# A change to a kernel

A Trainium2 kernel in Tile for eight cores. Each change is traced through the code before it is run; then its result is given, and at the end why.

## The inputs

From the reference program:

~~~python
kernel_name = 'mk_xattn_seq_d2_seqx_r4_44d6f7'
~~~

The reference program's inputs, by name, type and shape, before any split over the cores:

~~~text
x: bfloat16 [2, 512, 320]
ctx_768: bfloat16 [2, 1024, 192]
L0_xattn_Wq: bfloat16 [320, 320]
L0_xattn_Wk: bfloat16 [192, 320]
L0_xattn_Wv: bfloat16 [192, 320]
L0_xattn_Wq_ca: bfloat16 [4, 320]
L0_xattn_Wk_ca: bfloat16 [192, 320]
L0_xattn_Wv_ca: bfloat16 [192, 320]
L0_xattn_Wout: bfloat16 [320, 320]
L0_xattn_b_out: bfloat16 [320]
L1_xattn_n1_g: bfloat16 [320]
L1_xattn_n1_b: bfloat16 [320]
L1_xattn_q1: bfloat16 [320, 320]
L1_xattn_k1: bfloat16 [320, 320]
L1_xattn_v1: bfloat16 [320, 320]
L1_xattn_o1_w: bfloat16 [320, 320]
L1_xattn_o1_b: bfloat16 [320]
L1_xattn_n2_g: bfloat16 [320]
L1_xattn_n2_b: bfloat16 [320]
L1_xattn_q2: bfloat16 [320, 320]
L1_xattn_k2: bfloat16 [192, 320]
L1_xattn_v2: bfloat16 [192, 320]
L1_xattn_o2_w: bfloat16 [320, 320]
L1_xattn_o2_b: bfloat16 [320]
L1_xattn_n3_g: bfloat16 [320]
L1_xattn_n3_b: bfloat16 [320]
L1_xattn_ff_w1: bfloat16 [320, 2560]
L1_xattn_ff_b1: bfloat16 [2560]
L1_xattn_ff_w2: bfloat16 [1280, 320]
L1_xattn_ff_b2: bfloat16 [320]
~~~

## The kernel

This version passes the check below.

~~~python
import numpy as np
import ml_dtypes
from concourse import bass, mybir
from concourse.kernels.custom_comms.operand import DstId, remote_transfer
from concourse.libnrt import (
    PhysicalAddress,
    get_dma_mask_from_physical,
    logical_to_physical_core_id,
)
BF = mybir.dt.bfloat16
F32 = mybir.dt.float32
ACT = mybir.ActivationFunctionType
ALU = mybir.AluOpType
POOL = mybir.EngineType.Pool
EPS = 1e-5
CW = 51
def input_shard_spec():
    return {}
def _phys(node4):
    return [logical_to_physical_core_id(lg, node4, trn_type="TRN2") for lg in range(128)]
def _bf(a):
    return np.ascontiguousarray(np.asarray(a, np.float32).astype(ml_dtypes.bfloat16))
def _ap(base, *dims):
    return bass.AP(base.tensor, base.offset, [base.ap[0], *[list(d) for d in dims]])
def kernel(tc, ins, outs):
    nc = tc.nc
    out = outs[0]
    V, A, PE, G, SP = nc.vector, nc.scalar, nc.tensor, nc.gpsimd, nc.sync
    I = {k: v for k, v in ins.items()}
    W0 = lambda n: I["L0_xattn_" + n]
    W1 = lambda n: I["L1_xattn_" + n]
    idx = np.linspace(0, 191, 512).astype(np.int64)
    gat = np.zeros((4, CW, 128), np.float32)
    for q in range(4):
        for r in range(128):
            gat[q, idx[128 * q + r] - 47 * q, r] = 1.0
    msk = np.zeros((128, 4), np.float32)
    for p in range(128):
        msk[p, (p // 16) % 4] = 1.0
    c_gat = nc.inline_tensor(_bf(gat.reshape(4 * CW, 128)), "c_gat")
    c_id = nc.inline_tensor(_bf(np.eye(128)), "c_id")
    msk2 = np.zeros((128, 6), np.float32)
    msk2[:, 0:4] = msk
    for p in range(80):
        msk2[p, 4 + p // 40] = 1.0
    c_msk = nc.inline_tensor(_bf(msk2), "c_msk")
    pid = SP.partition_id()
    batch = pid // 4
    quad = pid % 4
    from contextlib import ExitStack
    with ExitStack() as st:
        wp = st.enter_context(tc.sbuf_pool(name="wp", bufs=1))
        kp = st.enter_context(tc.sbuf_pool(name="kp", bufs=2))
        pp = st.enter_context(tc.sbuf_pool(name="pp", bufs=4))
        psS = st.enter_context(tc.psum_pool(name="psS", bufs=2))
        psO = st.enter_context(tc.psum_pool(name="psO", bufs=2))
        psM = st.enter_context(tc.psum_pool(name="psM", bufs=2))
        def wt(name, shape, dt=BF):
            return wp.tile(shape, dt, name=name)
        xf = I["x"][:].flatten_outer_dims()
        cf = I["ctx_768"][:].flatten_outer_dims()
        ident = wt("ident", [128, 128])
        A.dma_start(out=ident[:], in_=c_id[:, :])
        apid = A.partition_id()
        aquad = apid % 4
        xb = wt("xb", [128, 4, 320])
        SP.dma_start(out=xb[:], in_=xf[bass.ds(batch * 512, 512), :].rearrange("(c p) d -> p c d", p=128))
        ctx = wt("ctx", [128, 8, 192])
        SP.dma_start(out=ctx[:], in_=cf[bass.ds(batch * 1024, 1024), :].rearrange("(p c) d -> p c d", p=128))
        cat = wt("cat", [4, CW])
        SP.dma_start(out=cat[:], in_=cf[bass.ds(batch * 1024 + 1020, 4), bass.ds(quad * 47, CW)])
        wqca = wt("wqca", [4, 320])
        A.dma_start(out=wqca[:], in_=W0("Wq_ca")[:])
        mask = wt("mask", [128, 6])
        A.dma_start(out=mask[:], in_=c_msk[:, :])
        def slc(name, src, p, k):
            t = wt(name, [p, k, 80])
            A.dma_start(out=t[:], in_=src[:, bass.ds(aquad * 80, 80)].rearrange("(c p) n -> p c n", p=p))
            return t
        wks = slc("wks", W0("Wk"), 96, 2)
        wqs = slc("wqs", W0("Wq"), 80, 4)
        wvs = slc("wvs", W0("Wv"), 96, 2)
        wkp = wt("wkp", [96, 2, 2, 64])
        wqp = wt("wqp", [80, 4, 2, 64])
        G.memset(wkp[:], 0.0)
        G.memset(wqp[:], 0.0)
        def ld192(eng, name, src, pad=0):
            t = wt(name, [96, 2, 320 + pad])
            eng.dma_start(out=t[:, :, 0:320], in_=src[:].rearrange("(c p) n -> p c n", p=96))
            return t
        def ld320(eng, name, src, n=320, pad=0):
            t = wt(name, [128, 3, n + pad])
            eng.dma_start(out=t[:, 0:2, 0:n], in_=src[0:256, :].rearrange("(c p) n -> p c n", p=128))
            eng.dma_start(out=t[0:64, 2, 0:n], in_=src[256:320, :])
            return t
        def ldrow(eng, name, src, n=320):
            t = wt(name, [1, n])
            eng.dma_start(out=t[:], in_=src[:].unsqueeze(0))
            return t
        wq = ld320(SP, "wq", W0("Wq"))
        wkca = ld192(SP, "wkca", W0("Wk_ca"))
        wvca = ld192(SP, "wvca", W0("Wv_ca"))
        wout = ld320(SP, "wout", W0("Wout"))
        gt = wt("gt", [CW, 128])
        SP.dma_start(out=gt[:], in_=c_gat[bass.ds(quad * CW, CW), :])
        b_out = ldrow(SP, "b_out", W0("b_out"))
        xr = wt("xr", [64, 2, 320])
        SP.dma_start(out=xr[:], in_=xf[bass.ds(pid * 128, 128), :].rearrange("(h p) d -> p h d", p=64))
        ctxo = wt("ctxo", [128, 2, 192])
        SP.dma_start(out=ctxo[:], in_=cf[bass.ds(batch * 1024 + quad * 256, 256), :].rearrange("(p c) d -> p c d", p=128))
        k2 = ld192(SP, "k2", W1("k2"), 64)
        v2 = ld192(SP, "v2", W1("v2"))
        lnv = wt("lnv", [6, 320])
        for i, n in enumerate(("n1_g", "n1_b", "n2_g", "n2_b", "n3_g", "n3_b")):
            SP.dma_start(out=lnv[i : i + 1, :], in_=W1(n)[:].unsqueeze(0))
        k1 = ld320(SP, "k1", W1("k1"), pad=64)
        v1 = ld320(SP, "v1", W1("v1"))
        q1 = ld320(SP, "q1", W1("q1"), pad=64)
        o1 = ld320(SP, "o1", W1("o1_w"))
        o1b = ldrow(SP, "o1b", W1("o1_b"))
        q2 = ld320(SP, "q2", W1("q2"), pad=64)
        o2 = ld320(SP, "o2", W1("o2_w"))
        o2b = ldrow(SP, "o2b", W1("o2_b"))
        w1 = ld320(SP, "w1", W1("ff_w1"), 2560)
        SP.dma_start(out=w1[64:65, 2, :], in_=W1("ff_b1")[:].unsqueeze(0))
        w2 = wt("w2", [128, 10, 320])
        SP.dma_start(out=w2[:], in_=W1("ff_w2")[:].rearrange("(c p) n -> p c n", p=128))
        fb2 = ldrow(SP, "fb2", W1("ff_b2"))
        def dup_tail(w):
            kn = w.shape[1]
            if kn == 2:
                G.tensor_copy(out=w[:, :, 320:384], in_=w[:, :, 256:320])
            else:
                G.tensor_copy(out=w[:, 0:2, 320:384], in_=w[:, 0:2, 256:320])
                G.tensor_copy(out=w[0:64, 2, 320:384], in_=w[0:64, 2, 256:320])
        ones = wt("ones", [1, 64])
        G.memset(ones[:], 1.0)
        rall = wt("rall", [128, 64], F32)
        G.memset(rall[:], 1.0)
        nhalf = wt("nhalf", [64, 1], F32)
        G.memset(nhalf[:], -0.5)
        v0a = wt("v0a", [128, 8, 2, 41])
        G.memset(v0a[:, :, :, 40:41], 1.0)
        v2o = wt("v2o", [128, 2, 10, 33])
        G.memset(v2o[:, :, :, 32:33], 1.0)
        k2o = wt("k2o", [128, 3, 256])
        xa = wt("xa", [128, 4, 8, 41])
        G.memset(xa[:, :, :, 40:41], 1.0)
        cva = wt("cva", [4, 8, 41])
        G.memset(cva[:, :, 40:41], 1.0)
        vs = [wt("vs%d" % h, [64, 10, 33]) for h in range(2)]
        ks = [wt("ks%d" % h, [128, 64, 3]) for h in range(2)]
        hT = [[wt("hT%d_%d" % (s, h), [128, 3, 64]) for h in range(2)] for s in range(3)]
        for h in range(2):
            G.memset(vs[h][:, :, 32:33], 1.0)
            G.memset(hT[2][h][64:65, 2, :], 1.0)
        ypay = [wt("ypay%d" % h, [64, 324]) for h in range(2)]
        for h in range(2):
            G.memset(ypay[h][:, 320:324], 0.0)
        kall = [wt("kall%d" % h, [128, 4, 192]) for h in range(2)]
        vall = [wt("vall%d" % h, [128, 2, 330]) for h in range(2)]
        orv = [wt("orv%d" % h, [64, 4, 80]) for h in range(2)]
        k2r = wt("k2r", [128, 4, 768])
        v2r = wt("v2r", [128, 4, 660])
        ybuf = wt("ybuf", [128, 8, 324])
        G.memset(ybuf[:], 0.0)
        cc = st.enter_context(
            tc.collective(
                replica_groups=[list(range(8))],
                shared_outs=[t[:] for t in (*kall, *vall, *orv, k2r, v2r, ybuf)],
                sems=8,
            )
        )
        same = _phys(0) == _phys(1)
        narm = 128 if same else 512
        def peers(arm, dests, per):
            ph = _phys(arm.node_id_4 & 1)
            lg = arm.logical % 128
            base = lg - lg % 8
            me = ph[lg]
            taken, res = 0, []
            for d in dests:
                pd = ph[base + d]
                free = get_dma_mask_from_physical(me, pd) & ~taken
                es = [e for e in range(16) if free >> e & 1][:per]
                assert len(es) == per
                m = sum(1 << e for e in es)
                taken |= m
                res.append((DstId(rid=arm.pa.rid, pnc=PhysicalAddress.from_phys(pd).pnc), m))
            return res
        passed = cc.remote_sem_update_broadcast(cc.sems[4]).ins
        def flat(t):
            return t.rearrange("p a b -> p (a b)") if len(t.shape) == 3 else t
        def send_group(sem, per, build, acquire):
            for arm in tc.SwitchCoreId([POOL], n=narm):
                r = arm.logical % 8
                tr = []
                lo = r - r % 4
                for d, (dst, m) in enumerate(peers(arm, range(lo, lo + 4), 4)):
                    es = [e for e in range(16) if m >> e & 1]
                    pieces = build(r % 4, d)
                    n = 4 // len(pieces)
                    for i, (src, to) in enumerate(pieces):
                        mk = sum(1 << e for e in es[n * i : n * i + n])
                        tr.append(remote_transfer(dst_ids=[dst], dma_engine_mask=mk, remote_sem=cc.sems[sem].sem,
                                                  src=src, dst=to))
                cc.remote_dma_fused(tr)
            cc.wait_inc(cc.sems[sem], 16, acquire=acquire)
        def send_kv(h):
            def build(r, d):
                hb = 64 * (r % 2)
                return [(flat(ks[h][:]), kall[h][:, r, :]), (flat(vs[h][:]), vall[h][hb : hb + 64, r // 2, :])]
            send_group(h, 2, build, [kall[h][:], vall[h][:]])
        def send_o(h):
            def build(r, d):
                return [(on0[h][64 * (d % 2) : 64 * (d % 2) + 64, d // 2, :], orv[h][:, r, :])]
            send_group(5 + h, 4, build, [orv[h][:]])
        def send_k2():
            def build(r, d):
                return [(flat(k2o[:]), k2r[:, r, :]), (v2o[:].rearrange("p c t d -> p (c t d)"), v2r[:, r, :])]
            send_group(7, 2, build, [k2r[:], v2r[:]])
        def send_y(h):
            for arm in tc.SwitchCoreId([POOL], n=narm):
                r = arm.logical % 8
                [(dst, m)] = peers(arm, [0], 8)
                cc.remote_dma_fused([
                    remote_transfer(dst_ids=[dst], dma_engine_mask=m, remote_sem=cc.sems[2 + h].sem,
                                    src=ypay[h][:], dst=ybuf[64 * h : 64 * h + 64, r, :])
                ])
                if r == 0:
                    cc.wait_inc(cc.sems[2 + h], 64, acquire=[ybuf[:]])
        def M(shape, dt=F32, name="M"):
            return psM.tile(shape, dt, name="M")
        def dup(base, n, step=160, cnt=64):
            return _ap(base, (step, 2), (1, cnt))
        def mm(o, l, r, start, stop, **kw):
            return PE.matmul(o, lhsT=l, rhs=r, start=start, stop=stop, **kw)
        nl = [0]
        def rcp(src, p):
            n = int(np.prod(src.shape[1:]))
            r = rall[0:p, nl[0] : nl[0] + n]
            nl[0] += n
            if len(src.shape) == 3:
                r = r.rearrange("p (a b) -> p a b", a=src.shape[1])
            V.reciprocal(out=r, in_=src)
            return r
        KC = ((0, 128), (1, 128), (2, 64))
        def bd(name, ps, n):
            t = wt(name, [80, 4, 2, n])
            for i in range(2):
                V.tensor_scalar(out=t[:, :, i, :], in0=ps, scalar1=mask[0:80, 4 + i : 5 + i], scalar2=None, op0=ALU.mult)
            return t
        V.tensor_copy(out=wkp[:, :, :, 0:40], in_=wks[:].rearrange("p c (h d) -> p c h d", h=2))
        V.tensor_copy(out=wqp[:, :, :, 0:40], in_=wqs[:].rearrange("p c (h d) -> p c h d", h=2))
        xbT = wt("xbT", [80, 4, 512])
        for t in range(4):
            ps = M([80, 512], BF)
            for c in range(4):
                PE.transpose(ps[:, c * 128 : (c + 1) * 128], xb[:, c, 80 * t : 80 * t + 80], ident[:])
            if t % 2 == 0:
                A.copy(out=xbT[:, t, :], in_=ps[:])
            else:
                V.tensor_copy(out=xbT[:, t, :], in_=ps[:])
        ps = M([80, 4, CW])
        for t in range(4):
            mm(ps[:, t, :], wqca[:, 80 * t : 80 * t + 80], cat[:], True, True)
        qc = bd("qc", ps[:], CW)
        G.tensor_copy(out=xa[:, :, :, 0:40], in_=xb[:].rearrange("p c (h d) -> p c h d", h=8))
        ctxT = wt("ctxT", [96, 2, 1024])
        def ctx_tr(hf):
            for k in range(2):
                ps = M([96, 512], BF)
                for c in range(4):
                    PE.transpose(ps[:, c * 128 : (c + 1) * 128], ctx[:, hf * 4 + c, 96 * k : 96 * k + 96], ident[:])
                if k == 0:
                    V.tensor_copy(out=ctxT[:, k, hf * 512 : hf * 512 + 512], in_=ps[:])
                else:
                    A.copy(out=ctxT[:, k, hf * 512 : hf * 512 + 512], in_=ps[:])
        ctx_tr(0)
        q0T = wt("q0T", [128, 512])
        ps = M([128, 512])
        for t in range(4):
            mm(ps[:], wqp[:, t].rearrange("p h d -> p (h d)"), xbT[:, t, :], t == 0, t == 3)
        V.tensor_copy(out=q0T[:], in_=ps[:])
        k0T = wt("k0T", [128, 1024])
        def k0proj(hf):
            ps = M([128, 512])
            for k in range(2):
                mm(ps[:], wkp[:, k].rearrange("p h d -> p (h d)"), ctxT[:, k, hf * 512 : hf * 512 + 512], k == 0, k == 1)
            V.tensor_copy(out=k0T[:, hf * 512 : hf * 512 + 512], in_=ps[:])
        def v0proj(hf):
            ps = M([128, 4, 80])
            for c in range(4):
                for k in range(2):
                    mm(ps[:, c, :], ctxT[:, k, (hf * 4 + c) * 128 : (hf * 4 + c + 1) * 128], wvs[:, k, :], k == 0, k == 1)
            V.tensor_copy(out=v0a[:, 4 * hf : 4 * hf + 4, :, 0:40], in_=ps[:].rearrange("p c (h d) -> p c h d", h=2))
        k0proj(0)
        S40 = 40.0**-0.5
        Oca = psO.tile([CW, 8, 41], F32, name="O")
        for g in range(2):
            S = psS.tile([128, 2, 512], F32, name="S")
            for c in range(2):
                for t in range(4):
                    mm(S[:, c, t * 2 * CW : (t + 1) * 2 * CW], xbT[:, t, (2 * g + c) * 128 : (2 * g + c + 1) * 128],
                       qc[:, t].rearrange("p i q -> p (i q)"), True, True)
            P = pp.tile([128, 2, 8 * CW], BF, name="Pc")
            A.activation(P[:], S[:, :, 0 : 8 * CW], ACT.Exp, scale=S40)
            for c in range(2):
                for hd in range(8):
                    mm(Oca[:, hd, :], P[:, c, hd * CW : (hd + 1) * CW], xa[:, 2 * g + c, hd, :],
                       g == 0 and c == 0 and hd == 0, g == 1 and c == 1, skip_group_check=True)
        def norm_ca(O, name):
            rc = rcp(O[:, :, 40], CW)
            hs = wt(name, [CW, 320])
            V.tensor_tensor(out=hs[:].rearrange("p (h d) -> p h d", h=8), in0=O[:, :, 0:40],
                            in1=rc.unsqueeze(2).to_broadcast([CW, 8, 40]), op=ALU.mult)
            return hs
        O0 = [None, None]
        on0 = [wt("on0_%d" % h, [128, 2, 80]) for h in range(2)]
        q0v = q0T[:].rearrange("p (r h q) -> p r h q", r=4, h=2)
        def l0_group(h, g):
            S = psS.tile([128, 2, 512], F32, name="S")
            for c in range(2):
                for hd in range(2):
                    mm(S[:, hd, c * 256 : (c + 1) * 256], k0T[64 * hd : 64 * hd + 40, (2 * g + c) * 128 : (2 * g + c + 1) * 128],
                       q0v[64 * hd : 64 * hd + 40, :, h, :], True, True)
            P = pp.tile([128, 2, 512], BF, name="P")
            A.activation(P[:], S[:], ACT.Exp, scale=S40)
            if O0[h] is None:
                O0[h] = psO.tile([128, 2, 2, 41], F32, name="O")
            n = 128 if g < 2 else 127
            for c in range(2):
                for b in range(2):
                    for hd in range(2):
                        mm(O0[h][:, b, hd, :], P[0:n, hd, c * 256 + b * 128 : c * 256 + b * 128 + 128], v0a[0:n, 2 * g + c, hd, :],
                           g == 0 and c == 0 and b == 0 and hd == 0, g == 3 and c == 1, skip_group_check=True)
        def l0_done(h):
            rc = rcp(O0[h][:, :, :, 40], 128)
            V.tensor_tensor(out=on0[h][:].rearrange("p b (h d) -> p b h d", h=2), in0=O0[h][:, :, :, 0:40],
                            in1=rc.unsqueeze(3).to_broadcast([128, 2, 2, 40]), op=ALU.mult)
            send_o(h)
        def tr64(src, dt=BF):
            ps = M([128, 3, 64], BF)
            for c, n in KC:
                PE.transpose(ps[0:n, c, :], src[:, c * 128 : c * 128 + n], ident[0:64, 0:64])
            OT = kp.tile([128, 3, 64], BF, name="OT")
            V.tensor_copy(out=OT[:, 0:2, :], in_=ps[:, 0:2, :])
            V.tensor_copy(out=OT[0:64, 2, :], in_=ps[0:64, 2, :])
            return OT
        def o_norm(O, npair, d, h):
            rc = rcp(O[:, :, 2 * d], 128)
            On = kp.tile([64, npair, 2, d], BF, name="On")
            for i in range(2):
                sl = slice(64 * i, 64 * i + 64)
                V.tensor_tensor(out=On[:, :, i, :], in0=O[sl, :, i * d : (i + 1) * d],
                                in1=rc[sl].unsqueeze(2).to_broadcast([64, npair, d]), op=ALU.mult)
            return tr64(On[:].rearrange("p t i d -> p (t i d)"))
        def o_proj(OT, w, brow, extra, resid, name, h):
            ps = M([64, 320])
            mm(ps[:], ones[0:1, :], brow[:], True, False)
            if extra is not None:
                mm(ps[:], extra[0], extra[1], False, False)
            for c, n in KC:
                mm(ps[:], OT[0:n, c, :], w[0:n, c, :], False, c == 2)
            x = wt("%s%d" % (name, h), [64, 320], F32)
            V.tensor_tensor(out=x[:], in0=ps[:], in1=resid, op=ALU.add)
            return x
        def lnorm(x, s, h):
            bs = kp.tile([64, 6], F32, name="bs")
            V.bn_stats(out=bs[:], in_=x[:])
            ag = kp.tile([64, 2], F32, name="ag")
            V.bn_aggr(out=ag[:], in_=bs[:])
            ve = kp.tile([64, 1], F32, name="ve")
            V.tensor_scalar(out=ve[:], in0=ag[:, 1:2], scalar1=EPS, scalar2=None, op0=ALU.add)
            rs = kp.tile([64, 1], F32, name="rs")
            G.tensor_tensor(out=rs[:], in0=ve[:], in1=nhalf[:], op=ALU.pow)
            z = kp.tile([64, 320], BF, name="z")
            V.tensor_scalar(out=z[:], in0=x[:], scalar1=ag[:, 0:1], scalar2=rs[:], op0=ALU.subtract, op1=ALU.mult)
            ps = M([128, 3, 64], BF)
            for c, n in KC:
                PE.transpose(ps[0:n, c, :], z[:, c * 128 : c * 128 + n], ident[0:64, 0:64])
            for c, n in KC:
                V.tensor_scalar(out=hT[s][h][0:n, c, :], in0=ps[0:n, c, :], scalar1=lnT[0:n, c, 2 * s : 2 * s + 1],
                                scalar2=lnT[0:n, c, 2 * s + 1 : 2 * s + 2], op0=ALU.mult, op1=ALU.add)
            return hT[s][h]
        def qkT(w, hs):
            ps = M([128, 3, 64])
            for u in range(3):
                for c, n in KC:
                    mm(ps[:, u, :], w[0:n, c, 128 * u : 128 * u + 128], hs[0:n, c, :], c == 0, c == 2)
            return ps
        def qbd(ps):
            qb = kp.tile([128, 3, 4, 64], BF, name="qb")
            for u in range(3):
                V.tensor_tensor(out=qb[:, u], in0=ps[:, u, :].unsqueeze(1).to_broadcast([128, 4, 64]),
                                in1=mask[:, 0:4].unsqueeze(2).to_broadcast([128, 4, 64]), op=ALU.mult)
            return qb
        def l1_main(O, qb, kfn, vfn, first, last):
            S = psS.tile([128, 2, 512], F32, name="S")
            for u in range(2):
                for j in range(2):
                    mm(S[:, j, u * 256 : (u + 1) * 256], kfn(64 * j, u),
                       qb[64 * j : 64 * j + 64, u].rearrange("p s q -> p (s q)"), True, True)
            P = pp.tile([128, 2, 512], BF, name="P")
            A.activation(P[:], S[:], ACT.Exp, scale=0.25)
            for j in range(2):
                for u in range(2):
                    for s in range(2):
                        o = u * 256 + s * 128
                        p = 4 * u + 2 * j + s
                        mm(O[:, p, :], P[:, j, o : o + 128], vfn(p), first and j == 0 and u == 0 and s == 0, last,
                           skip_group_check=True)
        def l1_tail(O, qb, kfns, vfns, last):
            n = len(kfns)
            w = 256 * (n // 2)
            S = psS.tile([128, 2, 512], F32, name="S")
            for c in range(n):
                b = 64 * (c % 2)
                mm(S[:, c % 2, (c // 2) * 256 : (c // 2) * 256 + 256], kfns[c](b, 2),
                   qb[b : b + 64, 2].rearrange("p s q -> p (s q)"), True, True)
            P = pp.tile([128, 2, 512], BF, name="P")
            A.activation(P[:, :, 0:w], S[:, :, 0:w], ACT.Exp, scale=0.25)
            for c in range(n):
                for s in range(2):
                    o = (c // 2) * 256 + s * 128
                    mm(O[:, 8 + s, :], P[:, c % 2, o : o + 128], vfns[c](8 + s), False, last and c == n - 1,
                       skip_group_check=True)
        v0proj(0)
        l0_group(0, 0)
        ctx_tr(1)
        k0proj(1)
        def caTr(hs, name):
            t = wt(name, [128, 3, CW])
            ps = M([128, 3, 64], BF)
            for c, n in KC:
                PE.transpose(ps[0:n, c, 0:CW], hs[:, c * 128 : c * 128 + n], ident[0:CW, 0:CW])
            V.tensor_copy(out=t[:, 0:2, :], in_=ps[:, 0:2, 0:CW])
            V.tensor_copy(out=t[0:64, 2, :], in_=ps[0:64, 2, 0:CW])
            return t
        caT = caTr(norm_ca(Oca, "cahs1"), "caT")
        l0_group(0, 1)
        v0proj(1)
        ps = M([80, 4, CW])
        for t in range(4):
            for c, n in KC:
                mm(ps[:, t, :], wq[0:n, c, 80 * t : 80 * t + 80], caT[0:n, c, :], c == 0, c == 2)
        q2c = bd("q2c", ps[:], CW)
        k2cT = wt("k2cT", [80, 4, 4])
        tok = [_ap(ctxT[:, k, 4 * 128 + 127 : 4 * 128 + 128], (128, 4)) for k in range(2)]
        ps = M([80, 4, 4])
        for t in range(4):
            for k in range(2):
                mm(ps[:, t, :], wkca[:, k, 80 * t : 80 * t + 80], tok[k], k == 0, k == 1)
        V.tensor_copy(out=k2cT[:], in_=ps[:])
        ps = M([4, 320])
        for k in range(2):
            mm(ps[:], tok[k], wvca[:, k, :], k == 0, k == 1)
        V.tensor_copy(out=cva[:, :, 0:40], in_=ps[:].rearrange("p (h d) -> p h d", h=8))
        S = psS.tile([128, 2, 512], F32, name="S")
        for t in range(4):
            mm(S[0:4, 0, t * 2 * CW : (t + 1) * 2 * CW], k2cT[:, t, :], q2c[:, t].rearrange("p i q -> p (i q)"), True, True)
        P2 = wt("P2", [4, 8 * CW])
        A.activation(P2[:], S[0:4, 0, 0 : 8 * CW], ACT.Exp, scale=S40)
        O2 = psM.tile([CW, 8, 41], F32, name="M")
        for hd in range(8):
            mm(O2[:, hd, :], P2[:, hd * CW : (hd + 1) * CW], cva[:, hd, :], hd == 0, True, skip_group_check=True)
        ca2T = caTr(norm_ca(O2, "cahs2"), "ca2T")
        ps = M([CW, 320])
        for c, n in KC:
            mm(ps[:], ca2T[0:n, c, :], wout[0:n, c, :], c == 0, c == 2)
        caW = wt("caW", [CW, 320])
        V.tensor_copy(out=caW[:], in_=ps[:])
        l0_group(0, 2)
        l0_group(0, 3)
        l0_done(0)
        dup_tail(k2)
        ctoT = wt("ctoT", [96, 2, 256])
        ps = M([96, 2, 256], BF)
        for k in range(2):
            for c in range(2):
                PE.transpose(ps[:, k, c * 128 : c * 128 + 128], ctxo[:, c, 96 * k : 96 * k + 96], ident[:])
        V.tensor_copy(out=ctoT[:], in_=ps[:])
        for us in ((0, 1), (2,)):
            ps = M([128, 2, 256])
            for i, u in enumerate(us):
                for k in range(2):
                    mm(ps[:, i, :], k2[:, k, 128 * u : 128 * u + 128], ctoT[:, k, :], k == 0, k == 1)
            V.tensor_copy(out=k2o[:, us[0] : us[-1] + 1, :], in_=ps[:, 0 : len(us), :])
        for c in range(2):
            ps = M([128, 320])
            for k in range(2):
                mm(ps[:], ctoT[:, k, c * 128 : (c + 1) * 128], v2[:, k, :], k == 0, k == 1)
            V.tensor_copy(out=v2o[:, c, :, 0:32], in_=ps[:].rearrange("p (t d) -> p t d", t=10))
        lnT = wt("lnT", [128, 3, 6], F32)
        ps = M([128, 3, 6], BF)
        for c, n in KC:
            PE.transpose(ps[0:n, c, :], lnv[:, c * 128 : c * 128 + n], ident[0:6, 0:6])
        V.tensor_copy(out=lnT[:, 0:2, :], in_=ps[:, 0:2, :])
        V.tensor_copy(out=lnT[0:64, 2, :], in_=ps[0:64, 2, :])
        for w in (k1, q1, q2):
            dup_tail(w)
        def chainA(h):
            OT = tr64(flat(orv[h][:]))
            x1 = o_proj(OT, wout, b_out, (gt[:, 64 * h : 64 * h + 64], caW[:]), xr[:, h, :], "x1", h)
            hs = lnorm(x1, 0, h)
            pk = qkT(k1, hs)
            V.tensor_copy(out=ks[h][:].rearrange("p q u -> p u q"), in_=pk[:])
            ps = M([64, 320])
            for c, n in KC:
                mm(ps[:], hs[0:n, c, :], v1[0:n, c, :], c == 0, c == 2)
            V.tensor_copy(out=vs[h][:, :, 0:32], in_=ps[:].rearrange("p (t d) -> p t d", t=10))
            send_kv(h)
            qb = qbd(qkT(q1, hs))
            return x1, qb
        X1, QB1 = [None, None], [None, None]
        for g in range(4):
            l0_group(1, g)
        l0_done(1)
        X1[0], QB1[0] = chainA(0)
        X1[1], QB1[1] = chainA(1)
        send_k2()
        O1 = [psO.tile([128, 10, 33], F32, name="O") for _ in range(2)]
        def kself(kh, c):
            def f(base, u):
                return _ap(kall[kh][base : base + 64, 2 * c, u : u + 1], (3, 128))
            return f
        def vself(kh, c):
            return lambda p: vall[kh][:, c, p * 33 : (p + 1) * 33]
        def selfpart(qh, kh, first, last):
            for c in range(2):
                l1_main(O1[qh], QB1[qh], kself(kh, c), vself(kh, c), first and c == 0, False)
            l1_tail(O1[qh], QB1[qh], [kself(kh, c) for c in range(2)], [vself(kh, c) for c in range(2)], last)
        selfpart(0, 0, True, False)
        selfpart(1, 0, True, False)
        selfpart(0, 1, False, True)
        def chainB(h):
            OT = o_norm(O1[h], 10, 16, h)
            x2 = o_proj(OT, o1, o1b, None, X1[h][:], "x2", h)
            hs = lnorm(x2, 1, h)
            return x2, qbd(qkT(q2, hs))
        X2, QB2 = [None, None], [None, None]
        X2[0], QB2[0] = chainB(0)
        selfpart(1, 1, False, True)
        X2[1], QB2[1] = chainB(1)
        def kx(c):
            def f(base, u):
                return k2r[base : base + 64, c // 2, u * 256 + (c % 2) * 128 : u * 256 + (c % 2) * 128 + 128]
            return f
        def vx(c):
            return lambda p: v2r[:, c // 2, (c % 2) * 330 + p * 33 : (c % 2) * 330 + (p + 1) * 33]
        def cross(h):
            O = psO.tile([128, 10, 33], F32, name="O")
            for g in range(2):
                for c in range(4 * g, 4 * g + 4):
                    l1_main(O, QB2[h], kx(c), vx(c), c == 0, False)
                cs = range(4 * g, 4 * g + 4)
                l1_tail(O, QB2[h], [kx(c) for c in cs], [vx(c) for c in cs], g == 1)
            return O
        def chainC(h, O):
            OT = o_norm(O, 10, 16, h)
            x3 = o_proj(OT, o2, o2b, None, X2[h][:], "x3", h)
            hs = lnorm(x3, 2, h)
            return x3, hs
        def ffproj(hs, off):
            ps = psS.tile([128, 2, 512], F32, name="S")
            f = ps[:].rearrange("p a b -> p (a b)")
            for u in range(10):
                for c, n in ((0, 128), (1, 128), (2, 65)):
                    mm(f[:, u * 64 : (u + 1) * 64], w1[0:n, c, off + u * 128 : off + (u + 1) * 128], hs[0:n, c, :], c == 0, c == 2)
            return f
        Oc = cross(0)
        x3, hs3 = chainC(0, Oc)
        X3, H3 = [x3, None], [hs3, None]
        Oc = cross(1)
        X3[1], H3[1] = chainC(1, Oc)
        for h in range(2):
            fg = ffproj(H3[h], 1280)
            ge = kp.tile([128, 640], BF, name="ge")
            A.activation(ge[:], fg[:, 0:640], ACT.Gelu)
            fa = ffproj(H3[h], 0)
            pr = kp.tile([128, 640], BF, name="pr")
            V.tensor_tensor(out=pr[:], in0=fa[:, 0:640], in1=ge[:], op=ALU.mult)
            ps = M([64, 320])
            mm(ps[:], ones[0:1, :], fb2[:], True, False)
            for u in range(10):
                mm(ps[:], pr[:, u * 64 : (u + 1) * 64], w2[:, u, :], False, u == 9)
            V.tensor_tensor(out=ypay[h][:, 0:320], in0=ps[:], in1=X3[h][:], op=ALU.add)
            send_y(h)
            SP.dma_start(out=out[:].flatten_outer_dims().rearrange("(r a p) f -> a p r f", r=8, a=2)[h],
                         in_=ybuf[64 * h : 64 * h + 64, :, 0:320])
        cc.wait_inc(cc.sems[4], passed.remote_sem_inc(), acquire=[ybuf[:]])
~~~

## The check

Each version is built for the chip and then run in the instruction-level simulator with its race detector on. The run must end, and the outputs must be finite and agree with the reference within bounds. A version can fail by a data race, a semaphore race, a deadlock, NaN or inf, wrong values, a read of memory that it has not written, or a refusal by the build. The simulator fills memory that was never written with NaN and refuses most reads of bytes that still belong to an earlier tile. Tile gives a tile its slot at its first write; tiles of one tag take their slots in the order in which the code first writes them, while other ready work may be reordered; a deadlock over slots is found when the kernel is built.

## Change 1, to the kernel above

~~~diff
--- before.py
+++ after.py
@@ -69,8 +69,9 @@
         SP.dma_start(out=ctx[:], in_=cf[bass.ds(batch * 1024, 1024), :].rearrange("(p c) d -> p c d", p=128))
         cat = wt("cat", [4, CW])
         SP.dma_start(out=cat[:], in_=cf[bass.ds(batch * 1024 + 1020, 4), bass.ds(quad * 47, CW)])
-        wqca = wt("wqca", [4, 320])
-        A.dma_start(out=wqca[:], in_=W0("Wq_ca")[:])
+        wqca = wt("wqca", [4, 8, 64])
+        V.memset(wqca[:], 0.0)
+        A.dma_start(out=wqca[:, :, 0:40], in_=W0("Wq_ca")[:].rearrange("p (h d) -> p h d", h=8))
         mask = wt("mask", [128, 6])
         A.dma_start(out=mask[:], in_=c_msk[:, :])
         def slc(name, src, p, k):
@@ -78,12 +79,15 @@
             A.dma_start(out=t[:], in_=src[:, bass.ds(aquad * 80, 80)].rearrange("(c p) n -> p c n", p=p))
             return t
         wks = slc("wks", W0("Wk"), 96, 2)
-        wqs = slc("wqs", W0("Wq"), 80, 4)
+        wqs = wt("wqs", [128, 4, 80])
+        for i in range(2):
+            A.dma_start(out=wqs[64 * i : 64 * i + 40], in_=W0("Wq")[:, bass.ds(aquad * 80, 80)].rearrange(
+                "(t i d) n -> i d t n", t=4, i=2)[i])
         wvs = slc("wvs", W0("Wv"), 96, 2)
         wkp = wt("wkp", [96, 2, 2, 64])
-        wqp = wt("wqp", [80, 4, 2, 64])
-        G.memset(wkp[:], 0.0)
-        G.memset(wqp[:], 0.0)
+        wqp = wt("wqp", [128, 4, 2, 64])
+        V.memset(wkp[:], 0.0)
+        V.memset(wqp[:], 0.0)
         def ld192(eng, name, src, pad=0):
             t = wt(name, [96, 2, 320 + pad])
             eng.dma_start(out=t[:, :, 0:320], in_=src[:].rearrange("(c p) n -> p c n", p=96))
@@ -144,8 +148,11 @@
         v2o = wt("v2o", [128, 2, 10, 33])
         G.memset(v2o[:, :, :, 32:33], 1.0)
         k2o = wt("k2o", [128, 3, 256])
-        xa = wt("xa", [128, 4, 8, 41])
-        G.memset(xa[:, :, :, 40:41], 1.0)
+        xa = wt("xa", [128, 4, 8, 64])
+        V.memset(xa[:, :, :, 41:64], 0.0)
+        V.memset(xa[:, :, :, 40:41], 1.0)
+        wqx = wt("wqx", [128, 3, 8, 64])
+        wkx = wt("wkx", [96, 2, 8, 64])
         cva = wt("cva", [4, 8, 41])
         G.memset(cva[:, :, 40:41], 1.0)
         vs = [wt("vs%d" % h, [64, 10, 33]) for h in range(2)]
@@ -235,6 +242,17 @@
             return _ap(base, (step, 2), (1, cnt))
         def mm(o, l, r, start, stop, **kw):
             return PE.matmul(o, lhsT=l, rhs=r, start=start, stop=stop, **kw)
+        zer = wt("zer", [128, 512])
+        V.memset(zer[:], 0.0)
+        bank = [None]
+        def keep(rhs, n=1, w=180):
+            for _ in range(n):
+                mm(bank[0][:, 330 : 330 + w], zer[0 : rhs.shape[0], 0:128], rhs, False, False, skip_group_check=True)
+        def newO():
+            O = psO.tile([128, 512], F32, name="O")
+            mm(O[:, :], zer[:, 0:128], zer[:], True, False, skip_group_check=True)
+            bank[0] = O
+            return O
         nl = [0]
         def rcp(src, p):
             n = int(np.prod(src.shape[1:]))
@@ -245,27 +263,27 @@
             V.reciprocal(out=r, in_=src)
             return r
         KC = ((0, 128), (1, 128), (2, 64))
-        def bd(name, ps, n):
-            t = wt(name, [80, 4, 2, n])
-            for i in range(2):
-                V.tensor_scalar(out=t[:, :, i, :], in0=ps, scalar1=mask[0:80, 4 + i : 5 + i], scalar2=None, op0=ALU.mult)
-            return t
-        V.tensor_copy(out=wkp[:, :, :, 0:40], in_=wks[:].rearrange("p c (h d) -> p c h d", h=2))
-        V.tensor_copy(out=wqp[:, :, :, 0:40], in_=wqs[:].rearrange("p c (h d) -> p c h d", h=2))
-        xbT = wt("xbT", [80, 4, 512])
+        xbT = wt("xbT", [128, 4, 512])
+        for c in range(4):
+            e = (V, G)[c % 2]
+            e.tensor_copy(out=xa[:, c, :, 0:40], in_=xb[:, c].rearrange("p (h d) -> p h d", h=8))
         for t in range(4):
-            ps = M([80, 512], BF)
+            ps = M([128, 512], BF)
             for c in range(4):
-                PE.transpose(ps[:, c * 128 : (c + 1) * 128], xb[:, c, 80 * t : 80 * t + 80], ident[:])
+                PE.transpose(ps[:, c * 128 : (c + 1) * 128], xa[:, c, 2 * t : 2 * t + 2, :].rearrange("p h d -> p (h d)"), ident[:])
             if t % 2 == 0:
                 A.copy(out=xbT[:, t, :], in_=ps[:])
             else:
                 V.tensor_copy(out=xbT[:, t, :], in_=ps[:])
-        ps = M([80, 4, CW])
+        ps = M([128, 4, CW])
         for t in range(4):
-            mm(ps[:, t, :], wqca[:, 80 * t : 80 * t + 80], cat[:], True, True)
-        qc = bd("qc", ps[:], CW)
-        G.tensor_copy(out=xa[:, :, :, 0:40], in_=xb[:].rearrange("p c (h d) -> p c h d", h=8))
+            mm(ps[:, t, :], wqca[:, 2 * t : 2 * t + 2, :].rearrange("p h d -> p (h d)"), cat[:], True, True)
+        qc = wt("qc", [128, 4, CW])
+        V.tensor_copy(out=qc[:], in_=ps[:])
+        V.tensor_copy(out=wkp[:, :, :, 0:40], in_=wks[:].rearrange("p c (h d) -> p c h d", h=2))
+        for i in range(2):
+            V.tensor_copy(out=wqp[64 * i : 64 * i + 40, :, :, 0:40],
+                          in_=wqs[64 * i : 64 * i + 40].rearrange("p c (h d) -> p c h d", h=2))
         ctxT = wt("ctxT", [96, 2, 1024])
         def ctx_tr(hf):
             for k in range(2):
@@ -296,19 +314,23 @@
             V.tensor_copy(out=v0a[:, 4 * hf : 4 * hf + 4, :, 0:40], in_=ps[:].rearrange("p c (h d) -> p c h d", h=2))
         k0proj(0)
         S40 = 40.0**-0.5
-        Oca = psO.tile([CW, 8, 41], F32, name="O")
+        Oca = newO()
+        Ocav = Oca[0:CW, 0:328].rearrange("p (h d) -> p h d", h=8)
         for g in range(2):
             S = psS.tile([128, 2, 512], F32, name="S")
             for c in range(2):
                 for t in range(4):
-                    mm(S[:, c, t * 2 * CW : (t + 1) * 2 * CW], xbT[:, t, (2 * g + c) * 128 : (2 * g + c + 1) * 128],
-                       qc[:, t].rearrange("p i q -> p (i q)"), True, True)
+                    for i in range(2):
+                        o = (c * 4 + t) * CW
+                        r = slice(64 * i, 64 * i + 64)
+                        mm(S[:, i, o : o + CW], xbT[r, t, (2 * g + c) * 128 : (2 * g + c + 1) * 128], qc[r, t, :], True, True)
             P = pp.tile([128, 2, 8 * CW], BF, name="Pc")
             A.activation(P[:], S[:, :, 0 : 8 * CW], ACT.Exp, scale=S40)
             for c in range(2):
                 for hd in range(8):
-                    mm(Oca[:, hd, :], P[:, c, hd * CW : (hd + 1) * CW], xa[:, 2 * g + c, hd, :],
-                       g == 0 and c == 0 and hd == 0, g == 1 and c == 1, skip_group_check=True)
+                    o = (c * 4 + hd // 2) * CW
+                    mm(Ocav[:, hd, :], P[:, hd % 2, o : o + CW], xa[:, 2 * g + c, hd, 0:41],
+                       False, g == 1 and c == 1, skip_group_check=True)
         def norm_ca(O, name):
             rc = rcp(O[:, :, 40], CW)
             hs = wt(name, [CW, 320])
@@ -322,18 +344,19 @@
             S = psS.tile([128, 2, 512], F32, name="S")
             for c in range(2):
                 for hd in range(2):
-                    mm(S[:, hd, c * 256 : (c + 1) * 256], k0T[64 * hd : 64 * hd + 40, (2 * g + c) * 128 : (2 * g + c + 1) * 128],
-                       q0v[64 * hd : 64 * hd + 40, :, h, :], True, True)
+                    mm(S[:, hd, c * 256 : (c + 1) * 256], k0T[64 * hd : 64 * hd + 64, (2 * g + c) * 128 : (2 * g + c + 1) * 128],
+                       q0v[64 * hd : 64 * hd + 64, :, h, :], True, True)
             P = pp.tile([128, 2, 512], BF, name="P")
             A.activation(P[:], S[:], ACT.Exp, scale=S40)
             if O0[h] is None:
-                O0[h] = psO.tile([128, 2, 2, 41], F32, name="O")
+                Oh = newO()
+                O0[h] = Oh[:, 0:164].rearrange("p (a b d) -> p a b d", a=2, b=2)
             n = 128 if g < 2 else 127
             for c in range(2):
                 for b in range(2):
                     for hd in range(2):
                         mm(O0[h][:, b, hd, :], P[0:n, hd, c * 256 + b * 128 : c * 256 + b * 128 + 128], v0a[0:n, 2 * g + c, hd, :],
-                           g == 0 and c == 0 and b == 0 and hd == 0, g == 3 and c == 1, skip_group_check=True)
+                           False, g == 3 and c == 1, skip_group_check=True)
         def l0_done(h):
             rc = rcp(O0[h][:, :, :, 40], 128)
             V.tensor_tensor(out=on0[h][:].rearrange("p b (h d) -> p b h d", h=2), in0=O0[h][:, :, :, 0:40],
@@ -408,7 +431,7 @@
                     for s in range(2):
                         o = u * 256 + s * 128
                         p = 4 * u + 2 * j + s
-                        mm(O[:, p, :], P[:, j, o : o + 128], vfn(p), first and j == 0 and u == 0 and s == 0, last,
+                        mm(O[:, p, :], P[:, j, o : o + 128], vfn(p), False, last,
                            skip_group_check=True)
         def l1_tail(O, qb, kfns, vfns, last):
             n = len(kfns)
@@ -437,20 +460,25 @@
             V.tensor_copy(out=t[:, 0:2, :], in_=ps[:, 0:2, 0:CW])
             V.tensor_copy(out=t[0:64, 2, :], in_=ps[0:64, 2, 0:CW])
             return t
-        caT = caTr(norm_ca(Oca, "cahs1"), "caT")
+        caT = caTr(norm_ca(Ocav, "cahs1"), "caT")
+        for c, n in KC:
+            G.tensor_copy(out=wqx[0:n, c, :, 0:40], in_=wq[0:n, c, :].rearrange("p (h d) -> p h d", h=8))
+        for k in range(2):
+            G.tensor_copy(out=wkx[:, k, :, 0:40], in_=wkca[:, k, :].rearrange("p (h d) -> p h d", h=8))
         l0_group(0, 1)
         v0proj(1)
-        ps = M([80, 4, CW])
+        ps = M([128, 4, CW])
         for t in range(4):
             for c, n in KC:
-                mm(ps[:, t, :], wq[0:n, c, 80 * t : 80 * t + 80], caT[0:n, c, :], c == 0, c == 2)
-        q2c = bd("q2c", ps[:], CW)
-        k2cT = wt("k2cT", [80, 4, 4])
+                mm(ps[:, t, :], wqx[0:n, c, 2 * t : 2 * t + 2, :].rearrange("p h d -> p (h d)"), caT[0:n, c, :], c == 0, c == 2)
+        q2c = wt("q2c", [128, 4, CW])
+        V.tensor_copy(out=q2c[:], in_=ps[:])
+        k2cT = wt("k2cT", [128, 4, 4])
         tok = [_ap(ctxT[:, k, 4 * 128 + 127 : 4 * 128 + 128], (128, 4)) for k in range(2)]
-        ps = M([80, 4, 4])
+        ps = M([128, 4, 4])
         for t in range(4):
             for k in range(2):
-                mm(ps[:, t, :], wkca[:, k, 80 * t : 80 * t + 80], tok[k], k == 0, k == 1)
+                mm(ps[:, t, :], wkx[:, k, 2 * t : 2 * t + 2, :].rearrange("p h d -> p (h d)"), tok[k], k == 0, k == 1)
         V.tensor_copy(out=k2cT[:], in_=ps[:])
         ps = M([4, 320])
         for k in range(2):
@@ -458,12 +486,15 @@
         V.tensor_copy(out=cva[:, :, 0:40], in_=ps[:].rearrange("p (h d) -> p h d", h=8))
         S = psS.tile([128, 2, 512], F32, name="S")
         for t in range(4):
-            mm(S[0:4, 0, t * 2 * CW : (t + 1) * 2 * CW], k2cT[:, t, :], q2c[:, t].rearrange("p i q -> p (i q)"), True, True)
-        P2 = wt("P2", [4, 8 * CW])
-        A.activation(P2[:], S[0:4, 0, 0 : 8 * CW], ACT.Exp, scale=S40)
+            for i in range(2):
+                r = slice(64 * i, 64 * i + 64)
+                mm(S[0:4, i, t * CW : (t + 1) * CW], k2cT[r, t, :], q2c[r, t, :], True, True)
+        P2 = wt("P2", [4, 2, 4 * CW])
+        A.activation(P2[:], S[0:4, :, 0 : 4 * CW], ACT.Exp, scale=S40)
         O2 = psM.tile([CW, 8, 41], F32, name="M")
         for hd in range(8):
-            mm(O2[:, hd, :], P2[:, hd * CW : (hd + 1) * CW], cva[:, hd, :], hd == 0, True, skip_group_check=True)
+            mm(O2[:, hd, :], P2[:, hd % 2, (hd // 2) * CW : (hd // 2 + 1) * CW], cva[:, hd, :], hd == 0, True,
+               skip_group_check=True)
         ca2T = caTr(norm_ca(O2, "cahs2"), "ca2T")
         ps = M([CW, 320])
         for c, n in KC:
@@ -497,8 +528,8 @@
             PE.transpose(ps[0:n, c, :], lnv[:, c * 128 : c * 128 + n], ident[0:6, 0:6])
         V.tensor_copy(out=lnT[:, 0:2, :], in_=ps[:, 0:2, :])
         V.tensor_copy(out=lnT[0:64, 2, :], in_=ps[0:64, 2, :])
-        for w in (k1, q1, q2):
-            dup_tail(w)
+        dup_tail(k1)
+        dup_tail(q1)
         def chainA(h):
             OT = tr64(flat(orv[h][:]))
             x1 = o_proj(OT, wout, b_out, (gt[:, 64 * h : 64 * h + 64], caW[:]), xr[:, h, :], "x1", h)
@@ -519,7 +550,7 @@
         X1[0], QB1[0] = chainA(0)
         X1[1], QB1[1] = chainA(1)
         send_k2()
-        O1 = [psO.tile([128, 10, 33], F32, name="O") for _ in range(2)]
+        O1 = [newO()[:, 0:330].rearrange("p (t d) -> p t d", t=10) for _ in range(2)]
         def kself(kh, c):
             def f(base, u):
                 return _ap(kall[kh][base : base + 64, 2 * c, u : u + 1], (3, 128))
@@ -538,6 +569,7 @@
             x2 = o_proj(OT, o1, o1b, None, X1[h][:], "x2", h)
             hs = lnorm(x2, 1, h)
             return x2, qbd(qkT(q2, hs))
+        dup_tail(q2)
         X2, QB2 = [None, None], [None, None]
         X2[0], QB2[0] = chainB(0)
         selfpart(1, 1, False, True)
@@ -549,7 +581,7 @@
         def vx(c):
             return lambda p: v2r[:, c // 2, (c % 2) * 330 + p * 33 : (c % 2) * 330 + (p + 1) * 33]
         def cross(h):
-            O = psO.tile([128, 10, 33], F32, name="O")
+            O = newO()[:, 0:330].rearrange("p (t d) -> p t d", t=10)
             for g in range(2):
                 for c in range(4 * g, 4 * g + 4):
                     l1_main(O, QB2[h], kx(c), vx(c), c == 0, False)
~~~

### Trace

1. Hunks in order.
- `wqca` becomes [4,8,64]: `V.memset`, then a DMA into columns 0:40.
- `wqs` becomes [128,4,80], filled by two DMAs at partitions 0:40 and 64:104. `wqp` gets 128 partitions. The `wkp` and `wqp` memsets move to V.
- `xa` becomes [128,4,8,64], with memsets of 41:64 and 40:41. New tiles `wqx` [128,3,8,64] and `wkx` [96,2,8,64].
- New `zer`, `keep` and `newO`; `newO` uses tag "O" of psO.
- `bd` goes. `xbT`, `qc`, `q2c` and `k2cT` take 128 rows, two heads at 64-row offsets.
- `Oca`, `O0`, `O1` and the cross accumulators come from `newO`; their matmuls all use start False.
- Context scores are split by i over the two banks of S. `l0_group` contracts 64 rows instead of 40.
- G copies fill columns 0:40 of `wqx` and `wkx`. `P2` becomes [4,2,204].
- `dup_tail(q2)` moves after the definition of `chainB`.

2. `wqca`. `V.memset(wqca[:], 0.0)` covers all 8x64 columns, then the DMA writes 0:40 of each head. Tile orders write after write. The lhsT `wqca[:, 2 * t : 2 * t + 2, :]` is 128 columns, so `ps[128,4,51]` has zeros in rows 40:64 and 104:128. It fills 204 fp32, 816 bytes, one bank. `qc` is therefore fully written and finite.

3. `wqs` and `wqp`. The rearrange `(t i d) n -> i d t n` gives, for i=0, [40,4,80] with source row 80t+d; for i=1, row 80t+40+d. The destination `wqs[64 * i : 64 * i + 40]` has the same shape. Are rows 40:64 of `wqs` read? The copies use `wqs[64 * i : 64 * i + 40]`, so no. `wqp` rows 40:64 and 104:128 and columns 40:64 are zeros from `V.memset(wqp[:], 0.0)`. Those reads are covered.

4. `xa` and `xbT`. Columns 41:64 are 0, column 40 is 1, and columns 0:40 come from V (c=0,2) and G (c=1,3); all 64 columns have a writer. The transpose of heads 2t and 2t+1 gives 128 rows: row 64i+d holds x column 40(2t+i)+d, row 64i+40 holds 1. Does that 1 disturb a sum? In `q0T` it meets `wqp` row 40, zero; in the context scores it meets `qc` row 40, zero. Values stand. The PV operand is `xa[..., 0:41]`, the same 41 columns as before.

5. `l0_group` with 64 rows. `wkp` pad columns are zero, so rows 40:64 of `k0T` are zero; the same rows of `q0T` are zero from the `wqp` pad columns. Contracting 64 rows adds zeros.

6. Context scores. For g=0, c=0, t=0: i=0 goes to bank 0 columns 0:51 and i=1 to bank 1. The last trip, c=1, t=3, has o=357 and ends at 408, which is 8*CW. The two row tiles write different banks, which meets the Trainium skill's PSUM rule that row tiles must not share a bank at once. Reading back: head hd is at bank hd%2, offset (4c+hd//2)*51, matching i and t. Consistent.

7. `newO` and accumulation. `mm(O[:, :], zer[:, 0:128], zer[:], True, False...)` writes zero over 512 columns and 128 partitions and sets every bit. Later start-False matmuls add to zero. The Trainium skill's PSUM page says a matmul without `first_mm` accumulates where the bit is set, so the sums are right.

8. psO slots, two. Order of first writes: Oca, O0[0], O0[1], O1[0], O1[1], cross(0), cross(1). O0[1] needs Oca, last read in `norm_ca`, which precedes it. O1[0] and O1[1] need both O0 tiles, read in `l0_done(0)` and `l0_done(1)` earlier. cross(0) needs O1[0], read by chainB(0); cross(1) needs O1[1], read by chainB(1). No tile waits on a later one. `keep` is defined but no printed line calls it. PSUM stays at 4+2+2 banks.

9. `wqx`. Who writes its 64 columns per head? Allocation: `wqx = wt("wqx", [128, 3, 8, 64])`, with no memset beside it, unlike `wqca`, `wqp`, `wkp` and `xa`. The only writer printed is `G.tensor_copy(out=wqx[0:n, c, :, 0:40], ...)`, columns 0:40. The reader is `mm(ps[:, t, :], wqx[0:n, c, 2 * t : 2 * t + 2, :].rearrange("p h d -> p (h d)"), ...)`: t=0 takes heads 0 and 1, 128 columns, of which 40:64 and 104:128 were never written. It is the same at t=3 with heads 6 and 7. The pool `wp` has bufs=1 and a separate name, so no other tile initializes those bytes.

10. `wkx` likewise: `G.tensor_copy(out=wkx[:, k, :, 0:40], ...)` is its only writer, and `mm(ps[:, t, :], wkx[:, k, 2 * t : 2 * t + 2, :]...)` reads all 64 columns per head.

11. Does anything discard the bad rows? Pad weight columns become output rows 40:64 and 104:128 of `ps`. `V.tensor_copy(out=q2c[:], in_=ps[:])` copies all 128 rows, and `k2cT` does the same. The scores then use `r = slice(64 * i, 64 * i + 64)`, contracting the pad rows, so NaN fill, if the read is let through, reaches every element of S[0:4], then P2, O2, `caW`, x1 and the output. No schedule avoids it.

12. Remaining places. `P2` [4,2,204] indexed by (hd%2, hd//2) matches S. `dup_tail(q2)` is issued before chainB(0) calls `qkT(q2, hs)`. V and G memsets and copies touch SBUF only, which is legal. SBUF growth is a few KiB per partition.

13. The certain fault is the never-written pad of `wqx` (and `wkx`), met first at the q2c matmul. It can be expected to appear as a read of unwritten memory, with NaN downstream as the same cause seen later. Nothing earlier in the run looks wrong, so the forecast is G, with E as the alternative label.

Verdict before the run: it reads memory that it has not written, or goes out of bounds (chance of passing: 3 in 100).

### Result

The version read memory that it had not written, or went out of bounds.

~~~text
concourse.bass_interp.WorkerFailure: Worker process crashed during simulation: 1 (exit code 1), 2 (exit code 1), 3 (exit code 1), 4 (exit code 1), 5 (exit code 1), 6 (exit code 1), 7 (exit code 1), 8 (exit code 1)
Worker 1 raised RuntimeError: Attempt to read data for sbuf tensor wqx_213 (id: 46) accessed memory that's partially uninitialized
(The other workers' errors are in this exception's `raised`, and on stderr.)
~~~

## Trying a fix

Steps 9 and 10 already found this fault. The message's sbuf tensor `wqx_213` is the tile `wqx` [128, 3, 8, 64], partially uninitialized because only columns 0:40 of each head are written. `wkx` [96, 2, 8, 64] has the same gap. Both need zeros in columns 40:64.

~~~diff
--- before.py
+++ after.py
@@ -154,4 +154,6 @@
         wqx = wt("wqx", [128, 3, 8, 64])
         wkx = wt("wkx", [96, 2, 8, 64])
+        V.memset(wqx[:, :, :, 40:64], 0.0)
+        V.memset(wkx[:, :, :, 40:64], 0.0)
         cva = wt("cva", [4, 8, 41])
         G.memset(cva[:, :, 40:41], 1.0)
~~~

The memsets cover columns 40:64 of every head and the copies cover 0:40, so each row that the matmuls read is fully written; rows 64:128 of the third `wqx` chunk are never read. The pad rows of `q2c` and `k2cT` become zero and add nothing to the scores. No tile or slot is added. What remains is a second fault hidden by the first, for instance in the start-False accumulation after `newO`, whose full-bank zero matmul should cover it. Chance of passing: 85 in 100.

The patched version passed the check.

The pass confirms that the unwritten pad was the fault and that nothing behind it fails the check; the patched version was not run on a chip. The patch cures the fault: both memsets write bytes that the matmuls read, disjoint from the copied columns. It gives up nothing of the change. No run tested the `wkx` line alone, so its need rests on the code.

## Why change 1 failed

Rule, from the message and the check's terms: a matmul's read of SBUF bytes that no instruction wrote is refused.

Before the change there was no padding here: the matmuls sliced `wq[0:n, c, 80 * t : 80 * t + 80]` and `wkca[:, k, 80 * t : 80 * t + 80]`, all loaded by DMA.

A chip would be harmed too (not run): whatever bytes SBUF held would enter the scores and corrupt the result unless they happened to be harmless.

The trace in hindsight. The forecast was right, by the real cause. Step 9 decided it, and step 10 gives the same for `wkx`, which no run shows on its own.

Two false statements. Step 11: "reaches every element of S[0:4]"; the matmuls write `S[0:4, i, t * CW : (t + 1) * CW]`, so 4 x 51 = 204 of 512 columns per bank. Step 12: "V and G memsets and copies touch SBUF only"; `V.tensor_copy(out=q2c[:], in_=ps[:])` reads PSUM, as do the `qc` and `k2cT` copies. V may do so; the G operands are indeed SBUF.

The patched version's pass shows that slots, `newO` and the 64-row contractions satisfy the check.

To carry over. When a change pads an operand to a wider stride and the reader takes the full stride, check for each padded tile separately that some instruction writes the pad columns before the read; memsets on sibling tiles prove nothing for the one that lacks it.
